# A change to a kernel

A Trainium2 kernel in raw Bass. Each change is traced through the code before it is run; then its result is given, and at the end why.

## The inputs

From the reference program:

~~~python
kernel_name = 'mk_macaron_d1_jaxref_r8_043eac'
_drawn_inputs = setup_inputs
def setup_inputs(seed: int=0):
    np.random.seed(seed)
    _w = jnp.asarray
    def _L0_attn_setup():
        import jax, jax.numpy as jnp
        import numpy as np
        from jax import lax
        N_EMBD = 128
        N_HEAD = 16
        HEAD_DIM = N_EMBD // N_HEAD
        EPS = 1e-06
        B, T = (4, 256)
        def _feature_map(x):
            return jax.nn.elu(x) + 1.0
        key = jax.random.key(seed)
        ks = jax.random.split(key, 5)
        scale = 1.0 / np.sqrt(N_EMBD)
        return {'x': jax.random.normal(ks[0], (B, T, N_EMBD), jnp.float32), 'W_attn': jax.random.normal(ks[1], (N_EMBD, 3 * N_EMBD), jnp.float32) * scale, 'b_attn': jax.random.normal(ks[2], (3 * N_EMBD,), jnp.float32) * 0.01, 'W_proj': jax.random.normal(ks[3], (N_EMBD, N_EMBD), jnp.float32) * scale, 'b_proj': jax.random.normal(ks[4], (N_EMBD,), jnp.float32) * 0.01}
    _L0_attn_in = _L0_attn_setup()
    def _L0_ffn_setup():
        import jax, jax.numpy as jnp
        import numpy as np
        B, S = (4, 64)
        H = 128
        I = 352
        E = 8
        K = 2
        IS = 176
        key = jax.random.key(seed)
        ks = jax.random.split(key, 8)
        def init(k, shape, fan_in):
            return (jax.random.normal(k, shape, jnp.float32) / np.sqrt(fan_in)).astype(jnp.float32)
        return {'hidden_states': jax.random.normal(ks[0], (B, S, H), jnp.float32), 'gate_w': init(ks[1], (H, E), H), 'Wg': init(ks[2], (E, H, I), H), 'Wu': init(ks[3], (E, H, I), H), 'Wd': init(ks[4], (E, I, H), I), 'Sg': init(ks[5], (H, IS), H), 'Su': init(ks[6], (H, IS), H), 'Sd': init(ks[7], (IS, H), IS)}
    _L0_ffn_in = _L0_ffn_setup()
    _d = {'L0_attn_x': _L0_attn_in['x'], 'L0_attn_W_attn': _L0_attn_in['W_attn'], 'L0_attn_b_attn': _L0_attn_in['b_attn'], 'L0_attn_W_proj': _L0_attn_in['W_proj'], 'L0_attn_b_proj': _L0_attn_in['b_proj'], 'L0_ffn_gate_w': _L0_ffn_in['gate_w'], 'L0_ffn_Wg': _L0_ffn_in['Wg'], 'L0_ffn_Wu': _L0_ffn_in['Wu'], 'L0_ffn_Wd': _L0_ffn_in['Wd'], 'L0_ffn_Sg': _L0_ffn_in['Sg'], 'L0_ffn_Su': _L0_ffn_in['Su'], 'L0_ffn_Sd': _L0_ffn_in['Sd']}
    _x0 = _d['L0_attn_x']
    _d['L0_attn_x'] = jax.random.normal(jax.random.fold_in(jax.random.key(seed), 1), (32, 256, 128), dtype=_x0.dtype)
    del _x0
    return _d
def setup_inputs(seed=0):
    import zlib
    import numpy as np
    out = dict(_drawn_inputs(seed))
    spreads = {}
    factors = {'L0_attn_b_attn': 3.526, 'L0_attn_b_proj': 3.795}
    for name, (base, spread) in spreads.items():
        noise = np.random.default_rng([zlib.crc32(name.encode()), seed]).standard_normal(out[name].shape)
        drawn = base * np.exp(spread * noise) if base else spread * noise
        out[name] = jnp.asarray(drawn.astype(out[name].dtype))
    for name, factor in factors.items():
        out[name] = (out[name] * factor).astype(out[name].dtype)
    return out
~~~

## The kernel

This version passes the check below. Parts that the changes do not touch are left out, as marked.

~~~python
import math
from contextlib import ExitStack
import concourse.bass as bass
from concourse import mybir
F32, F16, I32, U32 = mybir.dt.float32, mybir.dt.float16, mybir.dt.int32, mybir.dt.uint32
ALU = mybir.AluOpType
ACT = mybir.ActivationFunctionType
AX = mybir.AxisListType
P = 128
D = 128
E = 8
K = 2
FI = 352
FS = 176
B, S = 32, 256
T = B * S
TILE = P
NJ = 4
GT = NJ * TILE
NG = T // GT
HEADS, HD = 16, 8
BLK = 256
# ... lines 23 to 26 left out
SC = 2
UNITS = SC
SW = FS // SC
REGION = T + BLK
# ... lines 31 to 38 stand in the diff
EPS_LN, EPS_DEN = 1e-5, 1e-6
# ... lines 40 to 44 left out
ROWS_AHEAD = 4
def macaron(nc, x, w_attn, b_attn, w_proj, b_proj, gate_w, wg, wu, wd, sg, su, sd, out):
    ctx = ExitStack()
    with ctx:
        def sb(name, shape, dt=F32):
            return ctx.enter_context(nc.sbuf_tensor(name, shape, dt))
        def ps(name, shape, dt=F32):
            return ctx.enter_context(nc.psum_tensor(name, shape, dt))
        def sem(name):
            return ctx.enter_context(nc.semaphore(name))
        routed = nc.dram_tensor("routed_rows", (ROWS, WORDS), F32).ap()
        result = nc.dram_tensor("expert_results", (K * T, D), F32).ap()
        X = sb("X", [P, T // P * D])
        PR = sb("PR", [P, NG * NJ * K])
        WGU = sb("WGU", [P, 2, 2 * E * FP], F16)
        WG, WU = WGU[:, :, 0:E * FP], WGU[:, :, E * FP:2 * E * FP]
        WD = sb("WD", [P, 2, E * NC * D], F16)
# ... lines 62 to 70 stand in the diff
        taken = [0]
        def reused(pattern, **sizes):
# ... lines 73 to 78 left out
        small_w = prod[:, :, :].rearrange("p a w -> p (a w)")
        bias_f = sb("bias_f", [P, 4 * D])
        bias_l = sb("bias_l", [P, 4 * D], F16)
        bias = sb("bias", [P, 4 * D], F16)
        rows_a = sb("rows_a", [P, P], F16)
# ... lines 84 to 90 stand in the diff
        upto = sb("upto", [P, P])
# ... lines 92 to 94 left out
        base = sb("base", [P, E])
# ... lines 96 to 98 left out
        xn = sb("xn", [P, 2, NJ, D])
# ... lines 100 to 102 left out
        rstd = sb("rstd", [P, 4, NJ])
        shift = sb("shift", [P, 4, NJ])
        newton = sb("newton", [P, 4, NJ])
        row = [sb(f"row{v}", [P, NJ, WORDS]) for v in range(ROWS_AHEAD)]
# ... lines 107 to 109 left out
        which = sb("which", [P, NJ, E], U32)
        margin = sb("margin", [P, NJ])
        pick = sb("pick", [P, K, NJ, E])
        chosen = sb("chosen", [P, NJ, E], F16)
        posb = sb("posb", [P, NJ, E])
        pk = sb("pk", [P, K, NJ, E])
# ... lines 116 to 122 stand in the diff
        past = sb("past", [P, NBLK, E])
# ... lines 124 to 136 left out
        carrier = sb("carrier", [P, 2])
# ... lines 138 to 145 stand in the diff
        kv = reused("p (q a w) -> p q a w", q=2, a=2, w=KVW)
# ... lines 147 to 153 stand in the diff
        def bank(n, m=1):
            return PSUM[:, 512 * n:512 * (n + m)]
        PT = bank(0).bitcast(F16)
# ... lines 157 to 164 stand in the diff
        POS = [bank(6), bank(2)]
        KV0 = (3 * 512 - KVW) // 2
        PKV = bank(5, 3)[:, KV0:KV0 + KVW]
        PE_T = bank(7).bitcast(F16)
        PE_Y = bank(6)
        s_small_weights, s_first_tokens, s_tokens = sem("s_small_weights"), sem("s_first_tokens"), sem("s_tokens")
        s_filled, s_constants, s_weights_low, s_weights_high = sem("s_filled"), sem("s_constants"), sem("s_weights_low"), sem("s_weights_high")
        s_expert_weights, s_bias_zeroed = [sem(f"s_expert_weights{w}") for w in range(3)], sem("s_bias_zeroed")
        s_phase = sem("s_phase")
        s_gates_high, s_gates_low = sem("s_gates_high"), sem("s_gates_low")
# ... lines 175 to 182 stand in the diff
        s_block_rows = [sem(f"s_block_rows{v}") for v in range(XE)]
        s_block_turned, s_block_T, s_block_products, s_block_silu, s_block_hidden, s_block_high, s_block_low, s_block_out, s_block_results, s_block_places = (
            sem("s_block_turned"), sem("s_block_T"), sem("s_block_products"), sem("s_block_silu"), sem("s_block_hidden"), sem("s_block_high"), sem("s_block_low"),
            sem("s_block_out"), sem("s_block_results"), sem("s_block_places"))
        s_carrier = sem("s_carrier")
        s_ticket = sem("s_ticket")
        s_results = [sem("s_results0"), sem("s_results1")]
# ... lines 190 to 200 stand in the diff
                eng.wait_ge(s, v)
# ... lines 202 to 204 left out
        def pairs(eng, first, last, step, tail=2, head=2):
# ... lines 206 to 251 left out
        def cols(n, width, at=0, size=None):
            return bass.ds(n * width + at, width if size is None else size)
# ... lines 254 to 257 left out
        def _(sp):
            def tokens(ap, g):
                return ap[g * GT:(g + 1) * GT, :].rearrange("(j p) d -> p j d", p=P)
# ... lines 261 to 272 stand in the diff
                sp.dma_start(bias_f[r:r + 1, 3 * D:4 * D], b_proj.rearrange("(a n) -> a n", a=1)).then_inc(s_small_weights, 16)
            for g in range(2, 4):
                sp.dma_start(X3(g), tokens(x, g)).then_inc(s_second_tokens, 16)
            for g in range(4, NG):
                sp.dma_start(X3(g), tokens(x, g)).then_inc(s_tokens, 16)
# ... lines 278 to 345 left out
            sp.wait_ge(s_stored, 16 * NG)
        @block.gpsimd
        def _(pool):
# ... lines 349 to 352 left out
            pool.memset(rows_p[:, :], 0.0)
# ... lines 354 to 360 stand in the diff
            pool.memset(exp_i[:, NBLK:NBLK + 2], 0)
# ... lines 362 to 374 stand in the diff
            pool.affine_select(out=upto[:, :], in_=ones32[:, :], compare_op=ALU.is_ge, fill=0.0, base=0,
                               pattern=[[1, P]], channel_multiplier=-1)
            pool.affine_select(out=is_row[:, :], in_=is_row[:, :], compare_op=ALU.not_equal, fill=1.0, base=0,
                               pattern=[[-1, 2]], channel_multiplier=1)
# ... lines 379 to 388 left out
            def scatter(n, u):
# ... lines 390 to 392 left out
                for k in range(K):
                    for j in range(NJ):
                        pool.indirect_dma_start(routed, bass.IndirectOffsetOnAxis(ap=idx[u][:, k, j:j + 1], axis=0),
                                                row[u][:, j, :], None).then_inc(s_scattered[u], 16)
            def results(n, u):
# ... lines 398 to 402 left out
                for h in range(HALVES):
# ... lines 404 to 412 stand in the diff
                v4 = val[:, q, a, :, :].rearrange("p h (j i) -> p h j i", i=1).to_broadcast([P, HEADS, VD, HD])
                pool.tensor_tensor(kv[:, q, a, :].rearrange("p (h j i) -> p h j i", h=HEADS, j=VD), k4, v4, ALU.mult
                                   ).then_inc(s_outer, 1)
            def combine(g, u):
                pool.wait_ge(s_weighed, g - 1)
                for k in range(K):
                    pool.tensor_tensor(X3(g), X3(g), Y[u][:, :, k, :], ALU.add)
# ... lines 420 to 426 stand in the diff
                    fours(pool, 0, NG, scatter)
                else:
                    def step(m, u, route, attend, ready, settle):
# ... lines 430 to 437 stand in the diff
                            combine(m + 3, 1 - u)
# ... lines 439 to 443 left out
                        if settle:
                            scatter(m + (NG - 1), 1 - u)
                    for q in range(2):
                        pool.memset(val[:, q, :, :, HD:VD], 1.0)
                    streams_of(pool, step)
                for v in range(ROWS_AHEAD):
                    pool.wait_ge(s_scattered[v], scattered(f, v))
                phase_end(pool, 2 * f + 1)
# ... lines 452 to 456 left out
        def _(act):
            def part(dst, src):
                return act.activation(dst, src, ACT.Copy, scale=float(2 ** SWT))
            def expert_weights(w, b):
                if not isinstance(w, int):
                    for q in range(2):
                        act.wait_ge(s_expert_weights[q], 16)
                else:
                    act.wait_ge(s_expert_weights[2], 16 * NC)
                for dst, src in weight_parts(w, b):
                    last = part(dst[0], src)
                last.then_inc(s_weights_high, 1)
# ... lines 469 to 487 stand in the diff
            def evacuate(n, u):
                act.wait_ge(s_norm_turned, n + 1)
                act.activation(xT[u][:, :, :], PT[:, :].rearrange("p (a t) -> p a t", a=2), ACT.Copy).then_inc(s_xT, 1)
            def shared_silu(n, c):
# ... lines 492 to 501 stand in the diff
            def words(n, v, g, added=None):
                tanh(n)
                if added is not None:
                    act.wait_ge(s_projected, added + 1)
# ... lines 506 to 508 left out
                if not isinstance(n, int) or n >= ROWS_AHEAD:
                    act.activation(row[v][:, :, WORDS - 2], row[v][:, :, WORDS - 2], ACT.Copy,
                                   bias=float((2 if ffn[0] else ROWS_AHEAD) * K * GT))
                act.drain()
                pr = PR[:, cols(g, NJ * K)].rearrange("p (j k) -> p j k", k=K)
# ... lines 514 to 526 stand in the diff
                for a in range(2):
                    last = act.activation(val[:, q, a, :, 0:HD], PG[a][:, 2 * D:3 * D].rearrange("p (h j) -> p h j", h=HEADS),
                                          ACT.Copy, scale=2.0 ** -SF)
                last.then_inc(s_qkv_parts, 1)
            def weigh(g, u):
# ... lines 532 to 536 left out
                last.then_inc(s_weighed, 1)
            def weigh_last(g, u):
                act.wait_ge(s_YL[u], (g - u) * (16 // LAST) + 16)
                for j in range(NJ):
                    last = act.activation(YL[u][:, j, 1, :], YL[u][:, j, 1, :], ACT.Copy,
# ... lines 542 to 551 stand in the diff
                               scale=2.0 ** -(SX + SWT)).then_inc(s_block_silu, 1)
# ... lines 553 to 565 left out
            def experts(f):
# ... lines 567 to 583 left out
                act.drain().then_inc(s_block_silu, 1)
# ... lines 585 to 594 stand in the diff
                edge = isinstance(n, int)
                shared_silu(n, 0)
                if edge and n == 0:
# ... lines 598 to 606 left out
                if not edge or n < NG - 1:
# ... lines 608 to 614 stand in the diff
                    expert_weights(i, b)
                elif 10 <= n < 14:
                    expert_weights(2, n - 10)
                elif n == 14:
                    attention_weights()
            def streams(m, u, route, attend, ready, settle):
# ... lines 621 to 623 left out
                elif route:
                    act.wait_ge(s_projected, m + 1)
                    residual(m)
                if ready and not (isinstance(m, int) and m in (-2, NG - 3)):
                    weigh(m + 3, 1 - u)
# ... lines 629 to 635 stand in the diff
                    norm(n, u, m)
# ... lines 637 to 644 stand in the diff
                    evacuate(n, u)
# ... lines 646 to 652 stand in the diff
            o = 0
            for w, n in ((GW, E), (SGW, FS), (SUW, FS)):
                last = part(w[:, 0, :], small_w[:, o:o + n])
                o += n
            last.then_inc(s_gates_high, 1)
# ... lines 658 to 664 stand in the diff
            phase_end(act, 2)
            ffn[0] = 1
# ... lines 667 to 674 left out
        def _(pe):
            def product(dst, a, b, start=True, stop=True):
                pe.matmul(dst, a[0], b[0], start=start, stop=False)
                pe.matmul(dst, a[0], b[1], start=False, stop=False)
                return pe.matmul(dst, a[1], b[0], start=False, stop=stop)
            def transpose_group(src, s):
                for part in range(2):
                    for j in range(NJ):
                        mm = pe.transpose(PT[:, part * GT + j * P:part * GT + (j + 1) * P], src(part, j), ident[:, :])
                mm.then_inc(s, 1)
# ... lines 685 to 705 left out
            def gate_up(n, u, c):
# ... lines 707 to 712 left out
                if c == 1:
                    pe.wait_ge(s_shared_hidden, n * UNITS + 1)
                product(ups[0:SW, :], [SUW[:, 0, w], SUW[:, 1, w]], xh).then_inc(s_shared_ups, 1)
            def gates(n, u):
                wait(pe, s_shared_silu, n * UNITS)
                for c in range(UNITS):
                    w = slice(c * SW, (c + 1) * SW)
# ... lines 720 to 726 stand in the diff
                            ).then_inc(s_shared_ups, 1)
            def positions(n, read=0):
                pe.wait_ge(s_chosen, n + 1)
                wait(pe, s_sums_read, read)
# ... lines 731 to 733 left out
                for d in range(1, NJ + 1):
# ... lines 735 to 742 stand in the diff
                    pe.wait_ge(s_attention_added, m + 1)
# ... lines 744 to 760 stand in the diff
                    pe.wait_ge(s_xaT, m + 1)
                    if not isinstance(m, int) or m > 2:
                        pe.wait_ge(s_shared_hidden, (m + (NG - 2)) * UNITS)
                    else:
                        wait(pe, s_qkv_parts, m * 2)
                        wait(pe, s_features, m * 2)
                else:
                    pe.wait_ge(s_qkv_parts, m * 2 + 1)
# ... lines 769 to 776 stand in the diff
                wait(pe, s_sums_read, m * NJ + j)
                for lo, hi in ((0, 512 - KV0), (512 - KV0, 1024 - KV0), (1024 - KV0, KVW)):
                    mm = pe.matmul(PKV[:, lo:hi], upto[:, :], kv[:, q, a, lo:hi], start=True, stop=(a == 0))
                    if a:
                        mm = pe.matmul(PKV[:, lo:hi], ones32[:, :], kv[:, q, 0, lo:hi], start=False, stop=True)
                mm.then_inc(s_running_sums, 1)
            def y_transposes(m, route):
# ... lines 784 to 790 left out
                mm.then_inc(s_y_turned, 1)
            def project(m):
                if not isinstance(m, int) or m > 1:
                    pe.wait_ge(s_shared_added, m + (NG - 1))
                else:
# ... lines 796 to 807 stand in the diff
                wait(pe, s_block_T, n)
                for part in range(2):
                    for h in range(HALVES):
                        at = part * BLK + h * P
                        mm = pe.transpose(PE_T[:, at:at + P],
                                          xe[v][:, h, part * D // 2:(part + 1) * D // 2].bitcast(F16), ident[:, :])
                mm.then_inc(s_block_turned, 1)
# ... lines 815 to 873 left out
            def first_ffn(n, v, i=None, b=None):
# ... lines 875 to 881 left out
                if edge and n == 0:
# ... lines 883 to 892 stand in the diff
                n = m + NG
                if settle:
                    last = isinstance(m, int) and m >= NG - 1
                    if last:
                        pe.wait_ge(s_shared_hidden, (n - 1) * UNITS)
# ... lines 898 to 916 left out
                if ready:
                    for a in range(2):
                        qkv_products(m + 2, 1, a)
# ... lines 920 to 928 stand in the diff
# ... lines 929 to 933 left out
                if route:
                    positions(n, (m + 2) * NJ + 1 if ready else 0)
            ffn[0] = 0
            transposes(0, 0)
# ... lines 938 to 944 stand in the diff
            ffn[0] = 1
# ... lines 946 to 950 left out
        def _(dve):
            def low(dst, src, high, scale):
                return dve.scalar_tensor_tensor(out=dst, in0=src, scalar=float(2 ** scale), in1=high,
                                                op0=ALU.mult, op1=ALU.subtract)
# ... lines 955 to 960 left out
            def expert_weights(w, b, done):
                dve.wait_ge(s_weights_high, done)
                for dst, src in weight_parts(w, b):
                    low(dst[1], src, dst[0], SWT)
# ... lines 965 to 1013 left out
            def place(n, u, g):
# ... lines 1015 to 1019 left out
                dve.tensor_tensor(base[:, :], base[:, :], pos[:, NJ, :], ALU.add)
                pb = posb[:, :, :].rearrange("p (k j) e -> p k j e", k=1).to_broadcast([P, K, NJ, E])
                dve.tensor_tensor(pk[:, :, :, :], pick[:, :, :, :], pb, ALU.mult)
# ... lines 1023 to 1040 stand in the diff
                dve.tensor_copy(base_i[:, :], base[:, :]).then_inc(s_row_ends, 1)
            def tables():
                dve.tensor_tensor(nb[:, :], base[:, :], region0[:, :], ALU.subtract)
                dve.drain()
                dve.tensor_scalar(nb[:, :], nb[:, :], float(BLK - 1), None, ALU.add)
                dve.drain()
                dve.tensor_copy(nbi[:, :], nb[:, :])
                dve.drain()
                dve.tensor_single_scalar(nbi[:, :], nbi[:, :], BLK.bit_length() - 1, ALU.arith_shift_right)
                dve.drain()
                dve.tensor_copy(nb[:, :], nbi[:, :])
                dve.drain()
                dve.tensor_copy(cum[:, 0:1], nb[:, 0:1])
                for e in range(1, E):
                    dve.drain()
                    dve.tensor_tensor(cum[:, e:e + 1], cum[:, e - 1:e], nb[:, e:e + 1], ALU.add)
                dve.drain()
                dve.tensor_tensor(past[:, :, :], block_no[:, :].rearrange("p (b e) -> p b e", e=1).to_broadcast([P, NBLK, E]),
                                  cum[:, :].rearrange("p (b e) -> p b e", b=1).to_broadcast([P, NBLK, E]), ALU.is_ge)
                dve.drain()
                dve.tensor_reduce(eb[:, :], past[:, :, :], AX.X, ALU.add)
                dve.drain()
                dve.tensor_tensor(past[:, :, :], past[:, :, :],
                                  nb[:, :].rearrange("p (b e) -> p b e", b=1).to_broadcast([P, NBLK, E]), ALU.mult)
                dve.drain()
                dve.tensor_reduce(startb[:, :], past[:, :, :], AX.X, ALU.add)
                dve.drain()
                dve.tensor_tensor(rowf[:, :], block_no[:, :], startb[:, :], ALU.subtract)
                dve.drain()
                dve.tensor_scalar(startb[:, :], eb[:, :], float(REGION), None, ALU.mult)
                dve.drain()
                dve.scalar_tensor_tensor(out=rowf[:, :], in0=rowf[:, :], scalar=float(BLK), in1=startb[:, :],
                                         op0=ALU.mult, op1=ALU.add)
                dve.tensor_scalar(eb[:, :], eb[:, :], float(E - 1), None, ALU.min)
                dve.drain()
                dve.tensor_copy(row_i[:, :], rowf[:, :]).then_inc(s_tables, 1)
                dve.tensor_copy(exp_i[:, 0:NBLK], eb[:, :])
                dve.tensor_copy(base[:, :], region0[:, :])
# ... lines 1079 to 1147 left out
            def divide(m):
# ... lines 1149 to 1152 left out
                dve.drain()
# ... lines 1154 to 1177 stand in the diff
                dve.drain()
                dve.scalar_tensor_tensor(out=bias[:, :], in0=bias[:, :], scalar=is_row[:, 0:1], in1=bias_l[:, :],
# ... lines 1180 to 1183 left out
            def first_ffn(n, v, i=None, b=None):
                u = v % 2
                edge = isinstance(n, int)
# ... lines 1187 to 1199 stand in the diff
                    moments(0, 4)
                if not edge or n < NG - 1:
# ... lines 1202 to 1214 left out
                if not edge:
# ... lines 1216 to 1226 stand in the diff
            moments(0, 0)
# ... lines 1228 to 1247 left out
            def streams(m, u, route, attending, ready, settle):
                n = m + NG
                end = isinstance(m, int) and m == NG
                if route:
                    dve.wait_ge(s_attention_added, m + 1)
                    moments(0, m)
                if route or ready:
                    deviations(1)
# ... lines 1256 to 1277 stand in the diff
                    dve.wait_ge(s_combined, m + 4)
                    moments(1, m + 3)
                if attending:
# ... lines 1281 to 1285 left out
                if settle:
# ... lines 1287 to 1294 stand in the diff
            for u in range(2):
                dve.tensor_scalar(row[u][:, :, WORDS - 2], row[u][:, :, WORDS - 2], float(-K * (T - 2 * GT)), None, ALU.add)
# ... lines 1297 to 1324 left out
~~~

## The check

Each version is built for the chip and then run in the instruction-level simulator with its race detector on. The run must end, and the outputs must be finite and agree with the reference within bounds. A version can fail by a data race, a semaphore race, a deadlock, NaN or inf, wrong values, a read of memory that it has not written, or a refusal by the build. The simulator fills memory that was never written with NaN and refuses most reads of bytes that still belong to an earlier tile.

## Change 1, to the kernel above

~~~diff
--- before.py
+++ after.py
@@ -31,8 +31,8 @@
 ROWS = E * REGION + E * BLK
 WORDS = 130
 NOTOK = float(1 << 20)
-SX, SWT, SH, SY, SBIAS = 10, 8, 2, 4, 10
-SF = SX + SWT
+SX, SWT, SH, SBIAS = 10, 8, 2, 10
+SF = SX
 ONE_ROW = 32
 KAPPA = 1.0 / 0.3755206739412637 ** 2
 R1, R2 = -3.3344031124410334, 4.997372853377801
@@ -62,9 +62,9 @@
         GW = sb("GW", [P, 2, E], F16)
         SGW = sb("SGW", [P, 2, FS], F16)
         SUW = sb("SUW", [P, 2, FS], F16)
-        SDW = sb("SDW", [P, 2, SC * D], F16)
-        AW = sb("AW", [P, 2, 3 * D], F16)
-        PW = sb("PW", [P, 2, D], F16)
+        SDW = sb("SDW", [SW, SC * D])
+        AW = sb("AW", [P, 3 * D])
+        PW = sb("PW", [P, D])
         WSIZE = E * NC * D
         space = sb("space", [P, 3 * WSIZE])
         expert_w = [space[:, w * WSIZE:(w + 1) * WSIZE] for w in range(3)]
@@ -84,7 +84,6 @@
         rows_p = sb("rows_p", [P, P], F16)
         ident = sb("ident", [P, P], F16)
         ident32 = sb("ident32", [P, P])
-        ident_y = sb("ident_y", [P, P])
         exp_shift = sb("exp_shift", [P, 1])
         before = sb("before", [P, P], F16)
         ones16 = sb("ones16", [P, P], F16)
@@ -116,7 +115,7 @@
         th = sb("th", [P, NJ])
         idx = [sb(f"idx{v}", [P, K, NJ], U32) for v in range(ROWS_AHEAD)]
         ssil = sb("ssil", [SW, SC, GT])
-        shT = sb("shT", [SW, 2, SC, GT], F16)
+        hidden = [sb(f"hidden{u}", [SW, SC, GT]) for u in range(2)]
         nb = sb("nb", [P, E])
         nbi = sb("nbi", [P, E], I32)
         cum = sb("cum", [P, E])
@@ -138,8 +137,7 @@
         ticket = sb("ticket", [P, ROWS_AHEAD])
         Y = [reused("p (j k d) -> p j k d", j=NJ, k=K, d=D) for u in range(2)]
         YL = [space[:, u * K * GT:(u + 1) * K * GT].rearrange("p (j k d) -> p j k d", j=NJ, k=K) for u in range(LAST)]
-        xa = sb("xa", [P, 2, NJ, D], F16)
-        xaT = sb("xaT", [P, 2, GT], F16)
+        xaT = sb("xaT", [P, GT])
         expo = sb("expo", [P, 2, 2, 2 * D])
         qk = sb("qk", [P, 2, 2, 2 * D])
         val = sb("val", [P, 2, 2, HEADS, VD])
@@ -147,7 +145,7 @@
         num = reused("p (j h v) -> p j h v", j=NJ, h=HEADS, v=VD)
         rden = sb("rden", [P, NJ, HEADS])
         y32 = reused("p (j d) -> p j d", j=NJ, d=D)
-        yaT = sb("yaT", [P, 2, GT], F16)
+        yaT = sb("yaT", [P, GT])
         is_row = sb("is_row", [P, 2])
         ffn = [0]
         PSUM = ps("PSUM", [P, 8 * 512])
@@ -157,8 +155,6 @@
         PL = [bank(1), bank(5)]
         PG = [bank(3), bank(4)]
         PS = [[(bank(2), bank(4)), (bank(3), bank(5))], [(bank(3), bank(4)), (bank(3), bank(4))]]
-        HIDDEN = [bank(4, 2)[0:SW, :].rearrange("p (c t) -> p c t", c=SC),
-                  bank(1, 2)[0:SW, :].rearrange("p (c t) -> p c t", c=SC)]
         PQKV = bank(3, 2).rearrange("p (a c) -> p a c", a=2)
         PT32 = bank(0)
         PXN = bank(7).rearrange("p (j d) -> p j d", j=NJ)
@@ -175,8 +171,8 @@
         s_norm_high, s_norm_low, s_norm_turned, s_xT = sem("s_norm_high"), sem("s_norm_low"), sem("s_norm_turned"), sem("s_xT")
         s_logits, s_chosen, s_positions, s_placed_rows = sem("s_logits"), sem("s_chosen"), sem("s_positions"), sem("s_placed_rows")
         s_margin, s_tanh = sem("s_margin"), sem("s_tanh")
-        s_shared_gates, s_shared_ups, s_shared_silu, s_shared_hidden, s_shared_high, s_shared_low, s_shared_out, s_shared_added = (
-            sem("s_shared_gates"), sem("s_shared_ups"), sem("s_shared_silu"), sem("s_shared_hidden"), sem("s_shared_high"), sem("s_shared_low"), sem("s_shared_out"), sem("s_shared_added"))
+        s_shared_gates, s_shared_ups, s_shared_silu, s_shared_hidden, s_shared_out, s_shared_added = (
+            sem("s_shared_gates"), sem("s_shared_ups"), sem("s_shared_silu"), sem("s_shared_hidden"), sem("s_shared_out"), sem("s_shared_added"))
         s_scattered = [sem(f"s_scattered{v}") for v in range(ROWS_AHEAD)]
         s_row_words, s_second_tokens = sem("s_row_words"), sem("s_second_tokens")
         s_row_ends, s_padded, s_tables = sem("s_row_ends"), sem("s_padded"), sem("s_tables")
@@ -190,11 +186,11 @@
         s_Y = [sem("s_Y0"), sem("s_Y1")]
         s_YL = [sem(f"s_YL{u}") for u in range(LAST)]
         s_combined, s_weighed, s_deviations = sem("s_combined"), sem("s_weighed"), sem("s_deviations")
-        s_attn_high, s_attn_low, s_attn_turned, s_xaT = sem("s_attn_high"), sem("s_attn_low"), sem("s_attn_turned"), sem("s_xaT")
+        s_attn_rows, s_attn_turned, s_xaT = sem("s_attn_rows"), sem("s_attn_turned"), sem("s_xaT")
         s_qkv_products, s_qkv_parts, s_features, s_outer, s_running_sums, s_sums_read = (
             sem("s_qkv_products"), sem("s_qkv_parts"), sem("s_features"), sem("s_outer"), sem("s_running_sums"), sem("s_sums_read"))
-        s_y, s_y_high, s_y_turned, s_yaT, s_projected, s_attention_added = (
-            sem("s_y"), sem("s_y_high"), sem("s_y_turned"), sem("s_yaT"), sem("s_projected"), sem("s_attention_added"))
+        s_y, s_y_turned, s_yaT, s_projected, s_attention_added = (
+            sem("s_y"), sem("s_y_turned"), sem("s_yaT"), sem("s_projected"), sem("s_attention_added"))
         s_stored = sem("s_stored")
         def wait(eng, s, v):
             if not isinstance(v, int) or v > 0:
@@ -261,12 +257,13 @@
             sp.dma_start(X3(0), tokens(x, 0)).then_inc(s_first_tokens, 16)
             sp.dma_start(X3(1), tokens(x, 1)).then_inc(s_first_tokens, 16)
             o = 0
-            for w, n in ((gate_w, E), (sg, FS), (su, FS), (w_attn, 3 * D), (w_proj, D)):
+            for w, n in ((gate_w, E), (sg, FS), (su, FS)):
                 sp.dma_start(small_w[:, o:o + n], w).then_inc(s_small_weights, 16)
                 o += n
+            sp.dma_start(AW[:, :], w_attn).then_inc(s_small_weights, 16)
+            sp.dma_start(PW[:, :], w_proj).then_inc(s_small_weights, 16)
             for c in range(SC):
-                sp.dma_start(small_w[0:SW, o:o + D], sd[c * SW:(c + 1) * SW, :]).then_inc(s_small_weights, 16)
-                o += D
+                sp.dma_start(SDW[:, c * D:(c + 1) * D], sd[c * SW:(c + 1) * SW, :]).then_inc(s_small_weights, 16)
             sp.wait_ge(s_bias_zeroed, 1)
             for r in range(2):
                 sp.dma_start(bias_f[r:r + 1, 0:3 * D], b_attn.rearrange("(a n) -> a n", a=1)).then_inc(s_small_weights, 16)
@@ -354,7 +351,6 @@
             pool.memset(ones32[:, :], 1.0)
             pool.memset(ident[:, :], 0.0)
             pool.memset(ident32[:, :], 0.0)
-            pool.memset(ident_y[:, :], 0.0)
             pool.memset(exp_shift[:, :], SF * math.log(2.0) - 1.0)
             pool.memset(is_row[:, :], 0.0)
             pool.memset(pad_rows[:, :, :], 0.0)
@@ -362,13 +358,11 @@
             pool.drain()
             pool.memset(pad_rows[:, :, WORDS - 2:WORDS - 1], NOTOK)
             pool.memset(rows_a[0:2, :], 2.0 ** (SF - SBIAS))
-            pool.memset(rows_p[0:2, :], 2.0 ** (SY + SWT - SBIAS))
+            pool.memset(rows_p[0:2, :], 2.0 ** -SBIAS)
             pool.drain().then_inc(s_filled, 1)
             pool.affine_select(out=ident[:, :], in_=ident[:, :], compare_op=ALU.not_equal, fill=1.0, base=0,
                                pattern=[[-1, P]], channel_multiplier=1)
             pool.affine_select(out=ident32[:, :], in_=ident32[:, :], compare_op=ALU.not_equal, fill=1.0, base=0,
-                               pattern=[[-1, P]], channel_multiplier=1)
-            pool.affine_select(out=ident_y[:, :], in_=ident_y[:, :], compare_op=ALU.not_equal, fill=2.0 ** (SY + SWT), base=0,
                                pattern=[[-1, P]], channel_multiplier=1)
             pool.affine_select(out=before[:, :], in_=ones16[:, :], compare_op=ALU.is_gt, fill=0.0, base=0,
                                pattern=[[1, P]], channel_multiplier=-1)
@@ -404,9 +398,6 @@
                     pool.indirect_dma_start(result, bass.IndirectOffsetOnAxis(ap=eidx[u][:, h:h + 1], axis=0),
                                             ey[u][:, h, :], None, bounds_check=K * T - 1, oob_is_err=False
                                             ).then_inc(s_results[u], 16)
-            def low(n, dst, slot, high, s_high, s_low):
-                pool.wait_ge(s_high, n + 1)
-                pool.tensor_tensor(dst, xn[:, slot, :, :], high, ALU.subtract).then_inc(s_low, 1)
             def outer(m, q, a):
                 pool.wait_ge(s_features, m * 2 + (q + 1))
                 k4 = qk[:, q, a, D:2 * D].rearrange("p (h j i) -> p h j i", h=HEADS, j=1).to_broadcast([P, HEADS, VD, HD])
@@ -420,7 +411,9 @@
                     last = pool.drain()
                 last.then_inc(s_combined, 1)
             def row_low(n, u):
-                low(n, row[u][:, :, D // 2:D].bitcast(F16), 0, row[u][:, :, 0:D // 2].bitcast(F16), s_norm_high, s_norm_low)
+                pool.wait_ge(s_norm_high, n + 1)
+                pool.tensor_tensor(row[u][:, :, D // 2:D].bitcast(F16), xn[:, 0, :, :],
+                                   row[u][:, :, 0:D // 2].bitcast(F16), ALU.subtract).then_inc(s_norm_low, 1)
             for f in range(2):
                 ffn[0] = f
                 if f == 0:
@@ -430,8 +423,6 @@
                         if attend:
                             pool.wait_ge(s_deviations, m + (NG + 3))
                             outer(m + 1, 1, 0)
-                        if ready:
-                            low(m + 2, xa[:, 1, :, :], 1, xa[:, 0, :, :], s_attn_high, s_attn_low)
                         if attend:
                             outer(m + 1, 1, 1)
                         if ready and not (isinstance(m, int) and m in (-2, NG - 3)):
@@ -469,19 +460,21 @@
             def normalize(dst, slot, g):
                 xs = X3(g)
                 for j in range(NJ):
-                    act.activation(dst[:, j, :], xs[:, j, :], ACT.Identity, scale=rstd[:, slot, j:j + 1],
-                                   bias=shift[:, slot, j:j + 1])
-                act.drain()
+                    last = act.activation(dst[:, j, :], xs[:, j, :], ACT.Identity, scale=rstd[:, slot, j:j + 1],
+                                          bias=shift[:, slot, j:j + 1])
+                return last
             def norm_first(g, v, known):
                 act.wait_ge(s_deviations, known)
                 wait(act, s_norm_low, g)
                 normalize(PXN, v, g)
+                act.drain()
             def high_first(g, v):
                 wait(act, s_scattered[v], (g - v) * (16 * K * NJ // ROWS_AHEAD))
                 act.activation(row[v][:, :, 0:D // 2].bitcast(F16), PXN, ACT.Copy).then_inc(s_norm_high, 1)
             def norm(n, u, g):
                 act.wait_ge(s_deviations, g + (NG + 3))
                 normalize(xn[:, 0, :, :], 0, g)
+                act.drain()
             def high(n, u, g):
                 act.wait_ge(s_scattered[u], (g - u) * (16 * K * NJ // 2) + 16 * K * NJ * NG // ROWS_AHEAD)
                 act.activation(row[u][:, :, 0:D // 2].bitcast(F16), xn[:, 0, :, :], ACT.Copy).then_inc(s_norm_high, 1)
@@ -492,10 +485,6 @@
                 act.wait_ge(s_shared_gates, n * UNITS + (c + 1))
                 act.activation(ssil[:, c, :], PS[ffn[0]][c][0][0:SW, :], ACT.Silu,
                                scale=2.0 ** -(SX + SWT)).then_inc(s_shared_silu, 1)
-            def shared_high(n):
-                act.wait_ge(s_shared_hidden, n * UNITS + UNITS)
-                wait(act, s_shared_out, n)
-                act.activation(shT[:, 0, :, :], HIDDEN[ffn[0]], ACT.Copy).then_inc(s_shared_high, 1)
             def tanh(n):
                 act.wait_ge(s_margin, n + 1)
                 act.activation(th[:, :], margin[:, :], ACT.Tanh, scale=0.5 * 2.0 ** -(SX + SWT)).then_inc(s_tanh, 1)
@@ -514,13 +503,12 @@
                 for k in range(K):
                     last = act.activation(pr[:, :, k], th[:, :], ACT.Copy, scale=0.5 - k, bias=0.5)
                 last.then_inc(s_row_words, 1)
-            def norm_high(m):
+            def norm_attention(m):
                 act.wait_ge(s_deviations, m + (NG + 1))
-                normalize(xn[:, 1, :, :], 1, m)
-                act.activation(xa[:, 0, :, :], xn[:, 1, :, :], ACT.Copy).then_inc(s_attn_high, 1)
+                normalize(xn[:, 1, :, :], 1, m).then_inc(s_attn_rows, 1)
             def norm_evacuate(m):
                 act.wait_ge(s_attn_turned, m + 1)
-                act.activation(xaT[:, :, :], PT[:, :].rearrange("p (a t) -> p a t", a=2), ACT.Copy).then_inc(s_xaT, 1)
+                act.activation(xaT[:, :], PT32[:, :], ACT.Copy).then_inc(s_xaT, 1)
             def features(m, q):
                 act.wait_ge(s_qkv_products, m * NJ + (2 * q + 2))
                 act.activation(expo[:, q, :, :], PQKV[:, :, 0:2 * D], ACT.Exp, scale=2.0 ** -SF, bias=exp_shift[:, :])
@@ -542,10 +530,10 @@
                                           scale=PR[:, cols(g, NJ * K, j * K + 1, 1)])
                 last.then_inc(s_weighed, 1)
             def residual(m):
-                act.activation(X[:, bass.ds((m + 1) * GT - GT, GT)], POS[1], ACT.Copy, scale=2.0 ** -(SY + SWT)).then_inc(s_attention_added, 1)
-            def y_high(m):
+                act.activation(X[:, bass.ds((m + 1) * GT - GT, GT)], POS[1], ACT.Copy).then_inc(s_attention_added, 1)
+            def y_evacuate(m):
                 act.wait_ge(s_y_turned, m + 1)
-                act.activation(yaT[:, 0, :], PT32[:, :], ACT.Copy, scale=float(2 ** SY)).then_inc(s_y_high, 1)
+                act.activation(yaT[:, :], PT32[:, :], ACT.Copy).then_inc(s_yaT, 1)
             def silu(n, u):
                 act.wait_ge(s_block_products, n + 1)
                 act.activation(esil[u][:, :], PSUM[:, 1536 * u:1536 * u + 768], ACT.Silu,
@@ -585,10 +573,6 @@
                 act.drain().then_inc(s_block_high, 1)
                 act.drain().then_inc(s_block_results, 1)
             def attention_weights():
-                o = E + 2 * FS
-                for w, n in ((AW, 3 * D), (PW, D)):
-                    part(w[:, 0, :], small_w[:, o:o + n])
-                    o += n
                 act.activation(bias[:, :], bias_f[:, :], ACT.Copy, scale=2.0 ** SBIAS).then_inc(s_weights_high, 1)
             def first_ffn(n, v, i=None, b=None):
                 u = v % 2
@@ -608,7 +592,6 @@
                     words(n + 1, (v + 1) % 4, n + 1)
                 if not edge or n < NG - 2:
                     high_first(n + 2, (v + 2) % 4)
-                shared_high(n)
                 if not edge or n < NG - 3:
                     norm_first(n + 3, (v + 3) % 4, known(n + 3) if edge else i * 4 + (8 if b < 3 else 12))
                 if not edge:
@@ -629,7 +612,7 @@
                 if settle:
                     shared_silu(n - 1, 0)
                 if ready:
-                    norm_high(m + 2)
+                    norm_attention(m + 2)
                 if settle:
                     shared_silu(n - 1, 1)
                 if route:
@@ -637,8 +620,6 @@
                     high(n, u, m)
                 if ready:
                     norm_evacuate(m + 2)
-                if settle:
-                    shared_high(n - 1)
                 if ready:
                     features(m + 2, 0)
                 if route:
@@ -646,7 +627,7 @@
                 if ready:
                     features(m + 2, 1)
                 if attend:
-                    y_high(m + 1)
+                    y_evacuate(m + 1)
             ffn[0] = 0
             act.wait_ge(s_small_weights, 16 * 11)
             act.wait_ge(s_weights_low, 1)
@@ -658,7 +639,6 @@
             norm_first(0, 0, known(0))
             high_first(0, 0)
             evacuate(0, 0)
-            part(SDW[0:SW, 0, :], small_w[0:SW, o + 4 * D:o + 4 * D + SC * D]).then_inc(s_weights_high, 1)
             groups(act, first_ffn)
             phase_end(act, 1)
             experts(0)
@@ -720,7 +700,7 @@
                     product(PS[0][c][0][0:SW, :], [SGW[:, 0, w], SGW[:, 1, w]], [xT[u][:, a, :] for a in range(2)]
                             ).then_inc(s_shared_gates, 1)
             def ups(n, u):
-                wait(pe, s_shared_low, n)
+                wait(pe, s_shared_hidden, n * UNITS)
                 for c in range(UNITS):
                     w = slice(c * SW, (c + 1) * SW)
                     product(PS[0][c][1][0:SW, :], [SUW[:, 0, w], SUW[:, 1, w]], [xT[u][:, a, :] for a in range(2)]
@@ -735,8 +715,8 @@
                     mm = pe.matmul(pos[:, d * E:(NJ + 1) * E], ones16[:, :], ch[:, 0:(NJ + 1 - d) * E], start=False,
                                    stop=(d == NJ), skip_group_check=True)
                 mm.then_inc(s_positions, 1)
-            def down(n, m=None):
-                pe.wait_ge(s_shared_low, n + 1)
+            def down(n, u, m=None):
+                pe.wait_ge(s_shared_hidden, n * UNITS + UNITS)
                 if m is None:
                     wait(pe, s_shared_added, n)
                 else:
@@ -744,17 +724,18 @@
                 for j in range(NJ):
                     t = slice(j * P, (j + 1) * P)
                     for c in range(SC):
-                        h = slice(c * D, (c + 1) * D)
-                        mm = product(POS[ffn[0]][:, j * D:(j + 1) * D], [shT[:, 0, c, t], shT[:, 1, c, t]],
-                                     [SDW[0:SW, 0, h], SDW[0:SW, 1, h]], start=(c == 0), stop=(c == SC - 1))
+                        mm = pe.matmul(POS[ffn[0]][:, j * D:(j + 1) * D], hidden[u][:, c, t], SDW[:, c * D:(c + 1) * D],
+                                       start=(c == 0), stop=(c == SC - 1))
                 mm.then_inc(s_shared_out, 1)
             def attention_transposes(m):
-                pe.wait_ge(s_attn_low, m + 1)
+                pe.wait_ge(s_attn_rows, m + 1)
                 if not isinstance(m, int) or m > 1:
                     pe.wait_ge(s_yaT, m - 1)
                 else:
                     wait(pe, s_xaT, m)
-                transpose_group(lambda part, j: xa[:, part, j, :], s_attn_turned)
+                for j in range(NJ):
+                    mm = pe.transpose(PT32[:, j * P:(j + 1) * P], xn[:, 1, j, :], ident32[:, :])
+                mm.then_inc(s_attn_turned, 1)
             def qkv_products(m, q, a):
                 j = 2 * q + a
                 if q == 0:
@@ -769,8 +750,7 @@
                     pe.wait_ge(s_features, m * 2 + 1)
                 t = slice(j * P, (j + 1) * P)
                 pe.matmul(PG[a][:, 0:3 * D], rows_a[:, :], bias[:, 0:3 * D], start=True, stop=False)
-                product(PG[a][:, 0:3 * D], [xaT[:, 0, t], xaT[:, 1, t]], [AW[:, 0, :], AW[:, 1, :]], start=False
-                        ).then_inc(s_qkv_products, 1)
+                pe.matmul(PG[a][:, 0:3 * D], xaT[:, t], AW[:, :], start=False, stop=True).then_inc(s_qkv_products, 1)
             def running_sums(m, q, a):
                 j = 2 * q + a
                 pe.wait_ge(s_outer, m * NJ + (j + 1))
@@ -796,12 +776,11 @@
                     wait(pe, s_attention_added, m)
                 pe.matmul(POS[1], rows_p[:, :], bias[:, 3 * D:4 * D].rearrange("p (j d) -> p j d", j=1).to_broadcast([P, NJ, D]),
                           start=True, stop=False)
-                pe.matmul(POS[1], ident_y[:, :], X[:, cols(m, GT)], start=False, stop=False)
+                pe.matmul(POS[1], ident32[:, :], X[:, cols(m, GT)], start=False, stop=False)
                 pe.wait_ge(s_yaT, m + 1)
                 for j in range(NJ):
                     t = slice(j * P, (j + 1) * P)
-                    mm = product(POS[ffn[0]][:, j * D:(j + 1) * D], [yaT[:, 0, t], yaT[:, 1, t]], [PW[:, 0, :], PW[:, 1, :]],
-                                 start=False, stop=(j == NJ - 1))
+                    mm = pe.matmul(POS[1][:, j * D:(j + 1) * D], yaT[:, t], PW[:, :], start=False, stop=(j == NJ - 1))
                 mm.then_inc(s_projected, 1)
             def block_transposes(n, v):
                 pe.wait_ge(s_block_rows[v], (n - v) * (16 // XE) + 16)
@@ -883,10 +862,8 @@
                     transposes(1, 1)
                 if not edge or n < NG - 1:
                     logits(n + 1, 1 - u)
-                if edge and n == 1:
-                    pe.wait_ge(s_weights_low, 2)
                 if not edge or n > 0:
-                    down(n - 1)
+                    down(n - 1, 1 - u)
                 if not edge or 0 < n < NG - 1:
                     keep_warm(6)
             def streams(m, u, route, attend, ready, settle):
@@ -920,9 +897,9 @@
                 if settle:
                     if isinstance(m, int) and m == NG:
                         pe.wait_ge(s_shared_added, n - 1)
-                        down(n - 1, m - 1)
+                        down(n - 1, 1 - u, m - 1)
                     else:
-                        down(n - 1, m)
+                        down(n - 1, 1 - u, m)
                 if ready:
                     running_sums(m + 2, 0, 0)
                 if route:
@@ -938,7 +915,7 @@
             pe.wait_ge(s_gates_low, 1)
             logits(0, 0)
             groups(pe, first_ffn)
-            down(NG - 1)
+            down(NG - 1, 1)
             phase_end(pe, 1)
             experts(0)
             phase_end(pe, 2)
@@ -1023,18 +1000,17 @@
                 dve.drain()
                 wait(dve, s_ticket, n - 1)
                 dve.tensor_reduce(idx[u][:, :, :], pk[:, :, :, :], AX.X, ALU.max).then_inc(s_placed_rows, 1)
-            def shared(n, c):
+            def shared(n, u, c):
                 dve.wait_ge(s_shared_silu, n * UNITS + (c + 1))
                 dve.wait_ge(s_shared_ups, n * UNITS + (c + 1))
-                dve.scalar_tensor_tensor(out=HIDDEN[ffn[0]][:, c, :], in0=PS[ffn[0]][c][1][0:SW, :], scalar=2.0 ** (SH - SX - SWT),
+                if c == 0:
+                    wait(dve, s_shared_out, n - 1)
+                dve.scalar_tensor_tensor(out=hidden[u][:, c, :], in0=PS[ffn[0]][c][1][0:SW, :], scalar=2.0 ** -(SX + SWT),
                                          in1=ssil[:, c, :], op0=ALU.mult, op1=ALU.mult).then_inc(s_shared_hidden, 1)
-            def shared_low(n):
-                dve.wait_ge(s_shared_high, n + 1)
-                low(shT[:, 1, :, :], HIDDEN[ffn[0]], shT[:, 0, :, :], 0).then_inc(s_shared_low, 1)
             def shared_add(n, g):
                 dve.wait_ge(s_shared_out, n + 1)
                 xg = X[:, cols(g, GT)]
-                dve.scalar_tensor_tensor(out=xg, in0=POS[ffn[0]], scalar=0.5 * 2.0 ** -(SH + SWT), in1=xg,
+                dve.scalar_tensor_tensor(out=xg, in0=POS[ffn[0]], scalar=0.5, in1=xg,
                                          op0=ALU.mult, op1=ALU.add).then_inc(s_shared_added, 1)
             def ends():
                 dve.drain()
@@ -1154,24 +1130,13 @@
                 dve.tensor_tensor(y32[:, :, :].rearrange("p j (h i) -> p j h i", h=HEADS), num[:, :, :, 0:HD],
                                   rden[:, :, :].rearrange("p j (h i) -> p j h i", i=1).to_broadcast([P, NJ, HEADS, HD]),
                                   ALU.mult).then_inc(s_y, 1)
-            def y_low(m):
-                dve.wait_ge(s_y_high, m + 1)
-                low(yaT[:, 1, :], PT32[:, :], yaT[:, 0, :], SY).then_inc(s_yaT, 1)
             dve.wait_ge(s_first_tokens, 32)
             def row_low(n, u):
                 dve.wait_ge(s_norm_high, n + 1)
                 dve.tensor_tensor(row[u][:, :, D // 2:D].bitcast(F16), PXN,
                                   row[u][:, :, 0:D // 2].bitcast(F16), ALU.subtract).then_inc(s_norm_low, 1)
-            def down_weights():
-                dve.wait_ge(s_weights_high, 1)
-                o = E + 2 * FS + 4 * D
-                low(SDW[0:SW, 1, :], small_w[0:SW, o:o + SC * D], SDW[0:SW, 0, :], SWT).then_inc(s_weights_low, 1)
             def attention_weights():
-                dve.wait_ge(s_weights_high, 14)
-                o = E + 2 * FS
-                for w, n in ((AW, 3 * D), (PW, D)):
-                    low(w[:, 1, :], small_w[:, o:o + n], w[:, 0, :], SWT)
-                    o += n
+                dve.wait_ge(s_weights_high, 13)
                 low(bias_l[:, :], bias_f[:, :], bias[:, :], SBIAS)
                 dve.drain()
                 dve.tensor_scalar(bias_l[:, :], bias_l[:, :], is_row[:, 1:2], None, ALU.mult)
@@ -1187,13 +1152,11 @@
                 if edge and n == 0:
                     place(0, 0, 0)
                     deviations(3, 1, 4)
-                if edge and n == 1:
-                    down_weights()
                 if edge and n == NG - 1:
                     ends()
                     tables()
-                shared(n, 0)
-                shared(n, 1)
+                shared(n, u, 0)
+                shared(n, u, 1)
                 if edge and n == 0:
                     row_low(1, 1)
                     dve.wait_ge(s_tokens, 16 * (NG - 4))
@@ -1216,11 +1179,10 @@
                     moments(b, n + 6)
                 if (edge and n == 1) or b == 3:
                     deviations(4, 0, 4)
-                shared_low(n)
                 if not edge:
-                    expert_weights(i, b, i * 4 + (b + 2))
+                    expert_weights(i, b, i * 4 + (b + 1))
                 elif 10 <= n < 14:
-                    expert_weights(2, n - 10, n)
+                    expert_weights(2, n - 10, n - 1)
                 elif n == 14:
                     attention_weights()
             ffn[0] = 0
@@ -1256,22 +1218,20 @@
                 if isinstance(m, int) and m == -2:
                     combine_first(1)
                 if settle:
-                    shared(n - 1, 0)
+                    shared(n - 1, 1 - u, 0)
                 if attending:
                     attend(m + 1, 0, 1)
                 if settle:
-                    shared(n - 1, 1)
+                    shared(n - 1, 1 - u, 1)
                 if settle:
                     if attending:
                         dve.wait_ge(s_running_sums, (m + 1) * NJ + 3)
                     place(n - 1, 1 - u, m - 1)
                 if attending:
                     attend(m + 1, 1, 0)
-                if settle:
-                    if end:
-                        ends()
-                        tables()
-                    shared_low(n - 1)
+                if settle and end:
+                    ends()
+                    tables()
                 if ready:
                     features(m + 2, 0)
                 if ready and not (isinstance(m, int) and m == NG - 3):
@@ -1287,8 +1247,6 @@
                     shared_add(n - 1, m - 1)
                 if route:
                     choose(n, u, m)
-                if attending:
-                    y_low(m + 1)
                 if ready:
                     attend(m + 2, 0, 0)
             ffn[0] = 1
~~~

### Trace

1. Hunks in order.
- Constants: `SY` goes, `SF` 18 to 10.
- `SDW`, `AW`, `PW` become single fp32 tiles. `ident_y`, `xa`, `shT` go, `hidden[2]` arrives, `xaT`/`yaT` become fp32.
- PSUM alias `HIDDEN` (banks 4-5 and 1-2) goes.
- Semaphores `s_shared_high/low`, `s_attn_high/low`, `s_y_high` go, `s_attn_rows` arrives.
- SP loads weights straight into the new tiles.
- Pool loses `low` for attention; `rows_p` becomes 2^-10.
- ACT: `norm_attention`, `norm_evacuate`, `y_evacuate` (now incrementing `s_yaT`), no `shared_high`, fewer weight parts.
- PE: fp32 `down`, `attention_transposes`, `qkv_products`, `project`; `ups` waits on `s_shared_hidden`.
- DVE: `shared` writes `hidden[u]`; `shared_low`, `y_low`, `down_weights` go; weight counts drop by one.

2. Loads. `s_small_weights` gets 3 + 2 + 2 + 4 = 11 increments of 16, and `act.wait_ge(s_small_weights, 16 * 11)` matches. PE waits `s_gates_low` 1, which follows `s_gates_high`, which follows that ACT wait, so AW, PW and SDW have landed before PE reads them. `SDW[:, c*D:(c+1)*D]` is [88,128], as is the source.

3. Weight counts. Old `s_weights_high`: SDW 1, experts 2 to 13, attention 14. New: experts 1 to 12, attention 13. For i=0, b=0, `i*4+(b+1)` is 1; for i=1, b=3 it is 8; n=10 gives 9, n=13 gives 12; attention waits 13. All agree. The second `s_weights_low` increment goes with its printed PE wait for 2; wait for 1 stays. Its first producer is left out.

4. Scales. Normalised rows carry 2^SX; AW has scale 1, giving 2^10 = 2^SF. `rows_a` is 2^0 and bias 2^10 b, also 2^10. Exp scale, `exp_shift` and val's `2^-SF` follow SF. Project: 2^-10 times 2^10 b, X times identity, y times PW: all scale 1, and `residual` has no scale. Shared: ups 2^18 times 2^-18, SDW 1, `scalar=0.5`. 2^-10 is a normal fp16. The DVE constants in `features` and `divide` are left out.

5. Legality. Each fp32 matmul pairs two fp32 SBUF operands and writes fp32 PSUM. The transposes fill 4 × 128 = 512 columns of bank 0, exactly 2 KiB. The down output is 128 columns per j, with start on c=0 and stop on c=1, closed before the next j begins. A later j's start clears bits only after the earlier group is closed. Space grows by 4096 - 2048 - 512 = 1536 bytes per partition, small.

6. Does `hidden[u]` get overwritten under `down`? `shared(n,u,0)` waits `s_shared_out` n-1, reached when down(n-2) ends, the same slot's last reader. n=0,1: no wait is needed. n=2 waits 1. n=15 waits 14. down(n-1) is issued in PE's iteration n with slot 1-u, and `down(NG-1, 1)` has 15 odd. In streams both sides use 1-u. No cycle: in phase one down(n-2) needs hidden(n-2) and shared_add(n-3), both already made.

7. Can `shared_silu(n,0)` overwrite `ssil[:,0,:]` while DVE's `shared(n-1,0)` reads it? The removed `shared_high` held `act.wait_ge(s_shared_hidden, ...)`, and `gates(n)` waits only for the silu count. In the first phase ACT runs `words(n,...)` in iteration n-1; its `tanh` waits `s_margin` n+1. The only DVE work printed before `shared` in an iteration is for n=0 or the last; the work for group n sits after both `shared(n-1,·)`. The margin for n therefore follows those reads on the in-order DVE. In streams, `choose(n-1)` stands in step m-1 after `shared(n-2,·)`, and `words` for that group precedes silu(n-1) (call left out). This closes as far as the lines show.

8. PSUM under `ups`. `s_shared_hidden >= n*UNITS` means both reads of banks 4 and 5 for n-1 are complete; nothing else now lives there in phase one. Banks 2 and 3 remain guarded by the silu count.

9. Did `shared_low` also order PE behind `place`? In streams it sat after `place(n-1)`, which reads the positions. With ready true, `running_sums(m+2,0,0)` waits `s_sums_read` (m+2)*4, reached after `attend(m+1,1,1)`, later than place. `positions(n)` waits `s_chosen` n+1, also after place on DVE. For `logits` at m = NG-1, and for phase one after `ups`, the guard of its bank lies in left-out lines. This remains the one open access: a PE write of logits against a DVE read of positions.

10. Bank 0. In step m `attention_transposes(m+2)` waits `s_yaT` m+1: the y evacuation of group m, finished on ACT at the end of step m-1. At m=-2 and -1 it waits `s_xaT` 0 and 1. `s_yaT` now follows the only remaining reader of that y transpose, so its old meaning holds.

11. SBUF reuse around attention. `xn[:,1]`: norm_attention(m+2) follows norm_evacuate(m+1), which waited for its transposes. `xaT`: ACT's features(m+1,1) waited all four qkv products before the next evacuation. `yaT`: the residual of m waits `s_projected` m+1 before y_evacuate(m+1). `last` carries the increment on the in-order ACT queue.

12. `y32`: could the next divide overwrite it while PE transposes, with `y_low` gone? The next step's DVE begins with `wait_ge(s_attention_added, m+1)`; that residual needs project, which needs `s_yaT`, which needs `s_y_turned`. For y(0), made at m=-1, step 0 waits 1. Ordered.

13. `rstd` slots: DVE rewrites slot 1 in the next step; `features` on DVE first needs qkv parts that ACT makes after norm_attention. In phase one, DVE's `shared(n,0)` needs silu(n), behind ACT's norm_first(n+2) of the previous iteration. `margin` is likewise read by words before the silu that gates the next choose.

14. Scales, counts, reuse and bank 0 all close. The riskiest new access is the `ssil` rewrite, closed by `act.wait_ge(s_margin, n + 1)`; residual doubt lies in the logits guard of step 9. The forecast is a pass, with a data race as the likeliest failure.

Verdict before the run: it passes the check (chance of passing: 75 in 100).

### Result

The version failed with a data race.

~~~text
RaceCondition: Single-core race (core 0)
READ(val) without proper synchronization with prior op WRITE(val) which is Pool instruction #389, but this READ is only synchronized with Pool instructions through #388.
Prior Instruction I-1258 :  PL Memset wait:S[s_phase]>=10 out=[dt.float32@val_set+8:[[576, 128], [9, 32]]] mode=Const constant=1065353216 
Current Instruction I-1261 :  PL TensorTensor wait:S[s_features]>=1 out=[dt.float32@space_set+2048:[[9216, 128], [1, 1152]]] in=[dt.float32@qk_set+128:[[1024, 128], [8, 16], [0, 9], [1, 8]], dt.float32@val_set:[[576, 128], [1, 144], [0, 8]]] op=AluOpType.mult  update:S[s_outer]++1
~~~

## Trying a fix

The message names Pool's memset of `val`, I-1258 (Pool #389), and the `outer` product I-1261. That read waits `s_features` >= 1, but is ordered only behind Pool #388. The memset fills column `HD` of slot 0; the product reads all nine columns. Before the change, Pool's `low(m + 2, ...)` stood between them; its `s_attn_low` increment came back through PE, ACT and DVE as `s_features`. Removing that call left Pool's queue order alone. A repair must complete both memsets before `streams_of`; one drain there covers both slots. The same loss concerns step 9: `down` waited for `shared_low`, behind `place`, and now waits only for `s_shared_hidden`. At m = NG-1 no printed wait replaces it, so likely `logits` can pass `place`. In the streams `down` gets a wait for `s_placed_rows`.

~~~diff
--- before.py
+++ after.py
@@ -437,4 +437,5 @@
                     for q in range(2):
                         pool.memset(val[:, q, :, :, HD:VD], 1.0)
+                    pool.drain()
                     streams_of(pool, step)
                 for v in range(ROWS_AHEAD):
@@ -721,4 +722,5 @@
                     wait(pe, s_shared_added, n)
                 else:
+                    pe.wait_ge(s_placed_rows, n + 1)
                     pe.wait_ge(s_attention_added, m + 1)
                 for j in range(NJ):
~~~

The drain completes both memsets before any `outer`, as other Pool drains do after memsets. `place(n)` raises `s_placed_rows` once per group, so n + 1 is its count if no left-out line raises it too. The old `shared_low` also followed `place`, so the PE wait adds no cycle that the passing version lacked. A later stream race, or a scale in the left-out parts of `features` or `divide`, could still show. A pass is more likely than not. Chance of passing: 77 in 100.

The patched version passed the check.

The run confirms that the `val` read is now ordered; the patched version was not run on a chip. The drain removes the race that the checker reported. By the core mapping given below, a chip would not meet that fault, so for it the drain only quiets the check. "A repair must complete both memsets before `streams_of`" is stricter than needed: each memset has to be complete before the first `outer` that reads its slot. The `s_placed_rows` wait rests on left-out lines, no run tested it alone, and it may order `down` more than needed, giving up its overlap with `place`. "now waits only for `s_shared_hidden`" is false: in the streams `down` also has `pe.wait_ge(s_attention_added, m + 1)`.

## Why change 1 failed

The deciding rule, from the message, is that for the check Pool program order alone does not order a write before a later Pool read. In the passing kernel PE's wait for `s_attn_low` in `attention_transposes` tied the chain back to `outer` to a Pool instruction after the memsets. The change starts that chain at ACT with `s_attn_rows`, so no Pool increment after the memsets is in it.

On a chip both operands start at partition 0 and span 128, so each Q7 core reads what it wrote itself. The Trainium skill's GPSIMD page says a core starts the next instruction after finishing its share and limits the hazard to partitions another core wrote. By that page only the checker objects; not run on a chip.

The trace in hindsight. No step visited the place. Step 1 wrote "Pool loses `low` for attention", yet no later step listed the waits that went with it. Steps 10 and 11 followed bank 0, `xn[:,1]`, `xaT` and `yaT`, and did not ask what else the removed Pool instruction had ordered.

The printed lines showed otherwise: the diff replaces `pe.wait_ge(s_attn_low, m + 1)` by `pe.wait_ge(s_attn_rows, m + 1)`, and the `val` memsets stand directly before `streams_of` with no drain.

Step 14's "Scales, counts, reuse and bank 0 all close" lists no class that holds the first write and read of `val`, so its forecast of a pass was false, and it ranked the `ssil` rewrite as the riskiest new access. Step 9's "This remains the one open access" was false, since the `val` read was open too. Its question about the logits bank is not what the run reported. The patched version adds a wait there in the streams together with the drain, so its pass does not show whether that access was at fault. The 1536-byte growth in step 5 recounts correctly.

To carry over. When a change removes an engine's instruction that increments a semaphore, check which earlier writes of that engine, here the `val` memsets, were ordered before its own later reads only by the chain leading back from that increment.
